# A change to a kernel

A Trainium2 kernel in Tile. Each change is traced through the code before it is run; then its result is given, and at the end why.

## The inputs

The reference program's inputs, by name, type and shape:

~~~text
x: float32 [1, 512, 512]
ctx_1024: float32 [1, 8192, 512]
itok_BxS_0_4095: int32 [1, 512]
itok_BxS2_1_4095: int32 [1, 8192]
L0_xattn_W_q: float32 [512, 512]
L0_xattn_b_q: float32 [512]
L0_xattn_W_kv: float32 [512, 1024]
L0_xattn_b_kv: float32 [1024]
L0_xattn_W_o: float32 [512, 512]
L0_xattn_b_o: float32 [512]
L0_attn_w_qkv: float32 [512, 1536]
L0_attn_w_o: float32 [512, 512]
L0_attn_log_scale: float32 [16]
L0_ffn_router_w: float32 [32, 512]
L0_ffn_router_bias: float32 [32]
L0_ffn_gate_w: float32 [32, 128, 512]
L0_ffn_up_w: float32 [32, 128, 512]
L0_ffn_down_w: float32 [32, 512, 128]
L0_ffn_sgate_w: float32 [512, 512]
L0_ffn_sup_w: float32 [512, 512]
L0_ffn_sdown_w: float32 [512, 512]
~~~

## The kernel

This version passes the check below. Parts that the changes do not touch are left out, as marked.

~~~python
import numpy as np
import concourse.bass as bass
import concourse.bacc as _bacc
import concourse.tile as tile
from concourse import mybir
from concourse.bass_utils import run_bass_kernel_spmd
F32 = mybir.dt.float32
F32R = mybir.dt.float32r
F16 = mybir.dt.float16
I32 = mybir.dt.int32
U32 = mybir.dt.uint32
AF = mybir.ActivationFunctionType
# ... lines 13 to 23 left out
E = 32
# ... lines 25 to 47 left out
NFLOAT = 8
NSLOT = E + NFLOAT
# ... lines 50 to 95 left out
        self.pool, self.bufs = pool, bufs
    def tile(self, shape, dtype, **kw):
        kw.setdefault("bufs", self.bufs)
        return self.pool.tile(shape, dtype, **kw)
class Kernel:
# ... lines 101 to 103 left out
    def pool(self, name, bufs=1, side="left", space=None):
# ... lines 105 to 132 left out
    def ln_stats(self, xs, pool):
# ... lines 134 to 145 left out
        for _ in range(4):
# ... lines 147 to 150 left out
    def lnT_chunk(self, c, xh, xl, x, pool, psum, tag, stats=None):
# ... lines 152 to 155 left out
        ps = psum.tile([128, 4, 128], F32, tag=tag, name="lnT")
        for kc in range(4):
            nc.tensor.transpose(ps[:, kc, :], xn[:, kc * 128:(kc + 1) * 128], self.ident)
# ... lines 159 to 167 left out
    def kpiece(self, c, kab, x, pool, w, bias, n=BT):
        hi, lo = c
        ps = pool.tile([128, 512], F32, tag="proj", name="kps")
        self.mm3(ps[:, :n], [(w[0][:, kc, x * 128:x * 128 + 128], w[1][:, kc, x * 128:x * 128 + 128],
                              hi[:, kc, :], lo[:, kc, :]) for kc in range(4)])
        self.nc.scalar.activation(kab[:, x // 2, x % 2, :], ps[:, :n], AF.Identity, bias=bias[:, x:x + 1])
    def krot(self, kab, cs, out, n=BT):
        for _ in self.krot_steps(kab, cs, out, n):
            pass
    def krot_steps(self, kab, cs, out, n=BT):
# ... lines 178 to 183 left out
        yield
        nc.vector.tensor_tensor(t2[:], kab[:], sin, ALU.mult)
        yield
        nc.vector.tensor_tensor(t1[:, :, 0, :], t1[:, :, 0, :], t2[:, :, 1, :], ALU.subtract)
        nc.vector.tensor_tensor(t1[:, :, 1, :], t1[:, :, 1, :], t2[:, :, 0, :], ALU.add)
        yield
# ... lines 190 to 208 left out
    def vpiece(self, c, cc, half, st):
# ... lines 210 to 212 left out
        ps, t = st[cc], slice(cc * 128, cc * 128 + 128)
        self.mm3(ps[:], [(hi[:, kc, t], lo[:, kc, t], self.wv[0][:, kc, :], self.wv[1][:, kc, :])
                         for kc in ((0, 1), (2, 3))[half]], start=half == 0, stop=half == 1)
        if half == 1:
            v = self.vpool.tile([128, 512], F32, tag="v", name="v", bufs=8)
            self.nc.scalar.copy(v[:], ps[:])
            st.setdefault("v", []).append(v)
# ... lines 220 to 265 left out
    def xattn(self):
# ... lines 267 to 276 left out
        with self.pool("pro") as pro, self.pool("prop", 4, space=PSUM) as prop:
            pos = pro.tile([128, 1280], I32, tag="s4", name="pos")
            nc.gpsimd.dma_start(pos[:, 0:768], t["ypos"][0:1, 0:768].to_broadcast([128, 768]))
            nc.gpsimd.dma_start(pos[:, 768:1280], t["xpos"].to_broadcast([128, 512]))
            x = []
            def load_x(c):
                x.append(pro.tile([128, 512], F32, tag="s0", name="x", bufs=4))
# ... lines 284 to 298 left out
            nc.vector.tensor_scalar(ang[:], pos[:], self.cst[:, C_FREQ:C_FREQ + 1], None, ALU.mult)
# ... lines 300 to 327 left out
            nc.sync.dma_start(qst[97:98, :, :], t["rows"][0:1, :].rearrange("o (h q) -> o h q", q=512))
            for k in ksts:
                nc.sync.dma_start(k[96:98, :, :], t["rows"][2:4, 0:4096].rearrange("o (h q) -> o h q", q=BT))
# ... lines 331 to 349 left out
        with self.pool("loop") as lp:
# ... lines 351 to 377 left out
            for b in range(nb):
# ... lines 379 to 395 left out
                for u in range(8):
# ... lines 397 to 424 left out
                    if has:
# ... lines 426 to 433 left out
                        if u >= 3:
                            next(steps, None)
# ... lines 436 to 477 left out
    def load_qkv(self, lo_eng=None, hi_eng=None):
        nc = self.nc
        self.wqkv = tuple(self.aw.tile([128, 4, 1536], F32R, name="wqkv" + s) for s in "hl")
        for kc in range(4):
            for s in range(3):
                raw = self.ow.tile([128, 1, 512], F32, tag="st", name="wqkv_raw", bufs=2)
                nc.sync.dma_start(raw[:, 0, :], self.t["wqkv"][:, kc, s * 512:s * 512 + 512])
                d = slice(s * 512, s * 512 + 512)
                self.split(self.wqkv[0][:, kc, d], self.wqkv[1][:, kc, d], raw[:, 0, :], lo_eng, hi_eng)
    def tables(self, pool):
        nc, t = self.nc, self.t
        pos = pool.tile([128, 1024], I32, tag="s3", name="cpos")
        for g in range(8):
            nc.gpsimd.dma_start(pos[16 * g:16 * g + 16, :], t["ypos"][g:g + 1, :].to_broadcast([16, 1024]))
        ang = pool.tile([128, 1024], F32, tag="s4", name="cang")
        nc.vector.tensor_scalar(ang[:], pos[:], self.cst[:, C_FREQ:C_FREQ + 1], None, ALU.mult)
# ... lines 494 to 512 left out
        ps = psum.tile([128, 512], F32, tag=tag, name="o")
# ... lines 514 to 520 left out
    def attn(self, gen):
# ... lines 522 to 526 left out
        at = atc.__enter__()
# ... lines 528 to 543 left out
        nc.sync.dma_start(qst[97:98, :, :], t["rows"][0:1, :].rearrange("o (h q) -> o h q", q=512))
        nc.sync.dma_start(kst[96:98, :, :], t["rows"][2:4, :].rearrange("o (h q) -> o h q", q=512))
# ... lines 546 to 549 left out
        with self.pool("atps", 2, space=PSUM) as psp:
# ... lines 551 to 554 left out
            for g in range(2):
# ... lines 556 to 558 left out
                for half in range(2):
                    tk = slice(half * 256, half * 256 + 256)
                    for w in range(2):
                        for ab in range(2):
                            o = w * 512 + (g * 2 + ab) * 128
                            self.mm3(ps[w][:, ab, tk], [(wh[:, kc, o:o + 128], wl[:, kc, o:o + 128],
                                                         xh[:, kc, tk], xl[:, kc, tk]) for kc in range(4)])
# ... lines 566 to 580 left out
            for c in range(4):
                ps = psp.tile([128, 512], F32, tag="o", name="v2ps")
                q = slice(c * 128, c * 128 + 128)
                self.mm3(ps[:], [(xh[:, kc, q], xl[:, kc, q], wh[:, kc, 1024:1536], wl[:, kc, 1024:1536])
                                 for kc in range(4)])
# ... lines 586 to 676 left out
    def xattn_general(self):
        tc, nc, t = self.tc, self.nc, self.t
        with (self.pool("gatt") as gp, self.pool("genp", 2, space=PSUM) as pp):
# ... lines 680 to 684 left out
            nc.sync.dma_start(kst[96:98, :, :], t["rows"][2:4, 0:4096].rearrange("o (h q) -> o h q", q=BT))
# ... lines 686 to 748 left out
            self.open_o("wo")
            self.load_qkv()
            self.OT = self.norm_split(pvo, pls, self.ow, pp, "proj", self.bv, None)
    def exp_exact(self, out, x, pool):
        nc = self.nc
        shp = list(x.shape)
        k = pool.tile(shp, F32, name="ex_k")
        r = pool.tile(shp, F32, name="ex_r")
        nc.vector.tensor_scalar(k[:], x[:], float(np.float32(1 / np.log(2.0))), MAGIC, ALU.mult, ALU.add)
        nc.vector.tensor_scalar(k[:], k[:], MAGIC, None, ALU.subtract)
        nc.vector.scalar_tensor_tensor(r[:], k[:], -LN2_HI, x[:], ALU.mult, ALU.add)
        nc.vector.scalar_tensor_tensor(r[:], k[:], -LN2_LO, r[:], ALU.mult, ALU.add)
        co = [1 / 5040, 1 / 720, 1 / 120, 1 / 24, 1 / 6, 0.5, 1.0]
        nc.vector.tensor_scalar(out[:], r[:], 1 / 40320, co[0], ALU.mult, ALU.add)
        for c in co[1:] + [1.0]:
            nc.vector.tensor_tensor(out[:], out[:], r[:], ALU.mult)
            nc.vector.tensor_scalar(out[:], out[:], c, None, ALU.add)
        nc.vector.tensor_scalar(k[:], k[:], 127.0, 8388608.0, ALU.add, ALU.mult)
        ki = pool.tile(shp, I32, name="ex_ki")
        nc.vector.tensor_copy(ki[:], k[:])
        nc.vector.tensor_tensor(out[:], out[:], ki[:].bitcast(F32), ALU.mult)
    def open_ring(self):
        self.rgc = self.pool("ring", side="right")
        self.rg = self.rgc.__enter__()
        self.ring = {}
        self.wq_next = 0
        for _ in range(RING):
            self.next_weights()
    def next_weights(self):
        i = self.wq_next
        if i >= len(ORDER):
            return
        self.wq_next += 1
        first = i % (RING + RING2) < RING
        w = (self.rg if first else self.rg2).tile([128, 3, 512], F32, tag="ew", name="ew",
                                                  bufs=RING if first else RING2)
        kind, e = ORDER[i]
        if kind == "f":
            self.nc.gpsimd.indirect_dma_start(
                w[:].rearrange("p i n -> p (i n)"), None, self.t["we"].rearrange("e p i n -> (e p) (i n)"),
                bass.IndirectOffsetOnAxis(ap=self.fidx[:, e:e + 1], axis=0))
        else:
            self.nc.sync.dma_start(w[:], self.t["we" if kind == "e" else "ws"][e])
        self.ring[kind, e] = w
    def moe(self):
        tc, nc, t = self.tc, self.nc, self.t
        x = self.x
        od = self.dpool.tile([NSLOT * 128, 512], F32, name="od")
        xd = self.dpool.tile([512, 512], F32, name="xd")
        IO = bass.IndirectOffsetOnAxis
        with self.pool("mo") as mo, self.pool("mop", 2, space=PSUM) as mp:
            rw = mo.tile([128, 4, 32], F32, name="rw")
            nc.sync.dma_start(rw[:], t["rw"])
            rb = mo.tile([128, 32], F32, name="rb")
            nc.sync.dma_start(rb[:], t["rb"].to_broadcast([128, 32]))
            rt = mo.tile([128, R_END], F16, name="rt")
            nc.sync.dma_start(rt[:], t["route"])
            xt = mo.tile([128, 4, 512], F32, name="xt3")
            lg = mo.tile([128, 4, 32], F32, name="lg")
            for c in range(4):
                q = slice(c * 128, c * 128 + 128)
                self.oproj_chunk(c, self.OT, self.wo, x[:, c, :], x[:, c, :], mp, "a")
                xn = mo.tile([128, 512], F32, tag="xn", name="xn3", bufs=2)
                mean, rstd = self.ln_stats([x[:, c, :]], mo)[0]
                nc.vector.tensor_scalar(xn[:], x[:, c, :], mean, rstd, ALU.subtract, ALU.mult)
                nc.sync.dma_start(xd[q, :], xn[:])
                ps = mp.tile([128, 4, 128], F32, tag="b", name="lnT3")
                for kc in range(4):
                    nc.tensor.transpose(ps[:, kc, :], xn[:, kc * 128:(kc + 1) * 128], self.ident)
                nc.scalar.copy(xt[:, :, q], ps[:])
                ps = mp.tile([128, 512], F32, tag="c", name="rps")
                for kc in range(4):
                    nc.tensor.matmul(ps[:, :32], xt[:, kc, q], rw[:, kc, :], start=kc == 0, stop=kc == 3)
                nc.vector.tensor_tensor(lg[:, c, :], ps[:, :32], rb[:], ALU.add)
            self.owc.__exit__(None, None, None)
            if "x2" in self.dbg:
                nc.sync.dma_start(self.dbg["x2"], x[:])
            rg2c = self.pool("ring2", side="right")
            self.rg2 = rg2c.__enter__()
            for _ in range(RING2):
# ... lines 829 to 842 stand in the diff
                nc.vector.tensor_tensor(h[:], h[:], gu[1][:], ALU.mult)
                return h
            def shared_down(k, h):
                w = self.ring["s", k]
                for c in range(4):
                    ps = mp.tile([128, 512], F32, tag="b", name="sd")
                    nc.tensor.matmul(ps[:], h[:, c * 128:c * 128 + 128], w[:, 2, :], start=True, stop=True)
                    nc.vector.tensor_tensor(x[:, c, :], x[:, c, :], ps[:], ALU.add)
                self.next_weights()
            B3 = [128, 4, 32]
            bc = lambda v: v.unsqueeze(2).to_broadcast(B3)
            sm = mo.tile([128, 3, 4], F32, name="sm")
            m8 = mo.tile([128, 4, 8], F32, name="m8")
            i8 = mo.tile([128, 4, 8], U32, name="i8")
            f8 = mo.tile([128, 4, 8], F32, name="f8")
            nc.vector.tensor_reduce(sm[:, 0, :], lg[:], AX.X, ALU.max)
            nc.vector.tensor_tensor(lg[:], lg[:], bc(sm[:, 0, :]), ALU.subtract)
            nc.scalar.activation(lg[:], lg[:], AF.Exp)
            nc.vector.tensor_reduce(sm[:, 1, :], lg[:], AX.X, ALU.add)
            nc.vector.reciprocal(sm[:, 1, :], sm[:, 1, :])
            nc.vector.tensor_tensor(lg[:], lg[:], bc(sm[:, 1, :]), ALU.mult)
            for c in range(4):
                nc.vector.max(m8[:, c, :], lg[:, c, :])
                nc.vector.max_index(i8[:, c, :], m8[:, c, :], lg[:, c, :])
            nc.vector.tensor_copy(f8[:], i8[:])
            oh = mo.tile([128, 4, 4, 32], F32, name="oh")
            iota = self.cst[:, C_IOTA:C_IOTA + 32]
            B4 = [128, 4, 4, 32]
            nc.vector.tensor_tensor(oh[:], iota.unsqueeze(1).unsqueeze(1).to_broadcast(B4),
                                    f8[:, :, 0:4].unsqueeze(3).to_broadcast(B4), ALU.is_equal)
            M = mo.tile([128, 4, 32], F32, name="M")
# ... lines 874 to 881 stand in the diff
            for c in range(4):
                for cc in range(c + 1):
                    nc.tensor.matmul(pos[:, c * 32:c * 32 + 32], lt if cc == c else ones, M16[:, cc, :],
# ... lines 885 to 891 stand in the diff
            slots = rt[:, R_SLOT:R_SLOT + 128]
            ixp = mp.tile([128, 512], F32, tag="c", name="ixp")
            idx = mo.tile([128, NSLOT], I32, name="idx")
            def onehot(s):
                o = mo.tile([128, 4, 128], F16, tag="o1", name="o1", bufs=4)
                for c in range(4):
                    src = P1[:, c, s:s + 1] if s < E else self.fl[:, c, s - E:s - E + 1]
                    nc.vector.tensor_scalar(o[:, c, :], slots, src, tok[:, c:c + 1], ALU.is_equal, ALU.mult)
                nc.vector.tensor_tensor(o[:, 0:2, :], o[:, 0:2, :], o[:, 2:4, :], ALU.add)
                nc.vector.tensor_tensor(o[:, 0, :], o[:, 0, :], o[:, 1, :], ALU.add)
                oht[s] = o
            def dispatch(i, n=1):
                for s in range(i, i + n):
                    nc.tensor.matmul(ixp[:, s:s + 1], oht[s][:, 0, :], ones[:, 0:1], start=True, stop=True)
                nc.vector.tensor_copy(idx[:, i:i + n], ixp[:, i:i + n])
                for s in range(i, i + n):
                    xg[s] = mo.tile([128, 512], F32, tag="xg", name="xg", bufs=4)
                    nc.gpsimd.indirect_dma_start(xg[s][:], None, xd[:], IO(ap=idx[:, s:s + 1], axis=0))
            def floats():
                pad = mo.tile([128, 2, 48], F32, name="pad")
# ... lines 912 to 969 stand in the diff
                ps = mp.tile([128, 4, 128], F32, tag="a", name="xTp")
                for kc in range(4):
                    nc.tensor.transpose(ps[:, kc, :], xg[i][:, kc * 128:kc * 128 + 128], self.ident)
                xT[i] = mo.tile([128, 4, 128], F32, tag="xT", name="xT", bufs=3)
                nc.scalar.copy(xT[i][:], ps[:])
            def wts(i):
                return self.ring[("e", i) if i < E else ("f", i - E)]
            def gateup(i):
                w = wts(i)
                ps = mp.tile([128, 2, 128], F32, tag="b", name="gu")
                for kc in range(4):
                    nc.tensor.matmul(ps[:], xT[i][:, kc, :], w[:, 0:2, kc * 128:kc * 128 + 128],
                                     start=kc == 0, stop=kc == 3)
                hh[i] = mo.tile([128, 128], F32, tag="hh", name="hh", bufs=2)
                nc.scalar.activation(hh[i][:], ps[:, 0, :], AF.Silu)
                nc.vector.tensor_tensor(hh[i][:], hh[i][:], ps[:, 1, :], ALU.mult)
            def htr(i):
                ps = mp.tile([128, 512], F32, tag="c", name="hTp")
                nc.tensor.transpose(ps[:, 0:128], hh[i][:], self.ident)
                hT[i] = mo.tile([128, 128], F32, tag="hT", name="hT", bufs=2)
                nc.vector.tensor_copy(hT[i][:], ps[:, 0:128])
            def down(i):
                ps = mp.tile([128, 512], F32, tag="d", name="dn")
                nc.tensor.matmul(ps[:], hT[i][:], wts(i)[:, 2, :], start=True, stop=True)
                o = mo.tile([128, 512], F32, tag="ot", name="ot", bufs=3)
# ... lines 995 to 1009 stand in the diff
            for i in range(NSLOT):
                gateup(i)
                if i + 2 < NSLOT:
# ... lines 1013 to 1035 stand in the diff
        self.rgc.__exit__(None, None, None)
        self.xpc.__exit__(None, None, None)
    def ffn(self):
        tc, nc, t = self.tc, self.nc, self.t
        x = self.x
        with (self.pool("ff") as ff, self.pool("ffw", 2) as fw,
              self.pool("ffp", 2, space=PSUM) as fp):
            xh = ff.tile([128, 4, 512], F32R, name="xh3")
            xl = ff.tile([128, 4, 512], F32R, name="xl3")
            self.oln(self.OT, self.wo, x, xh, xl, ff, fp)
            self.owc.__exit__(None, None, None)
            if "x2" in self.dbg:
                nc.sync.dma_start(self.dbg["x2"], x[:])
            rw = ff.tile([128, 4, 32], F32, name="rw")
            nc.sync.dma_start(rw[:], t["rw"])
            rb = ff.tile([128, 32], F32, name="rb")
            nc.sync.dma_start(rb[:], t["rb"].to_broadcast([128, 32]))
            xt = ff.tile([128, 4, 512], F32, name="xt3")
            nc.vector.tensor_tensor(xt[:], xh[:].bitcast(F32), xl[:].bitcast(F32), ALU.add)
            W = ff.tile([128, 4, 32], F32, name="W")
            wd = self.dpool.tile([32, 512], F32, tag="wd", name="wd")
            wt = ff.tile([32, 512], F32, name="wt")
            for c in range(4):
                q = slice(c * 128, c * 128 + 128)
                ps = fp.tile([128, 512], F32, tag="tr", name="rps")
                for kc in range(4):
                    nc.tensor.matmul(ps[:, :32], xt[:, kc, q], rw[:, kc, :], start=kc == 0, stop=kc == 3)
                lg = ff.tile([128, 32], F32, tag="lg", name="lg", bufs=2)
                nc.vector.tensor_tensor(lg[:], ps[:, :32], rb[:], ALU.add)
                m8 = ff.tile([128, 8], F32, tag="m8", name="m8", bufs=2)
                i8 = ff.tile([128, 8], U32, tag="i8", name="i8", bufs=2)
                f8 = ff.tile([128, 8], F32, tag="f8", name="f8", bufs=2)
                sm = ff.tile([128, 4], F32, tag="sm", name="sm", bufs=2)
                nc.vector.tensor_reduce(sm[:, 0:1], lg[:], AX.X, ALU.max)
                nc.vector.tensor_scalar(sm[:, 0:1], sm[:, 0:1], -1.0, None, ALU.mult)
                ex = ff.tile([128, 32], F32, tag="ex", name="ex", bufs=2)
                nc.scalar.activation(ex[:], lg[:], AF.Exp, bias=sm[:, 0:1], accum_out=sm[:, 1:2])
                nc.vector.reciprocal(sm[:, 1:2], sm[:, 1:2])
                nc.vector.tensor_scalar(ex[:], ex[:], sm[:, 1:2], None, ALU.mult)
                nc.vector.max(m8[:], ex[:])
                nc.vector.max_index(i8[:], m8[:], ex[:])
                nc.vector.tensor_copy(f8[:], i8[:])
                nc.vector.tensor_reduce(sm[:, 2:3], m8[:, 0:4], AX.X, ALU.add)
                nc.vector.tensor_scalar(sm[:, 2:3], sm[:, 2:3], 1e-12, None, ALU.max)
                nc.vector.reciprocal(sm[:, 2:3], sm[:, 2:3])
                nc.vector.tensor_scalar(m8[:, 0:4], m8[:, 0:4], sm[:, 2:3], None, ALU.mult)
                iota = self.cst[:, C_IOTA:C_IOTA + 32]
                tmp = ff.tile([128, 32], F32, tag="tmp", name="tmp", bufs=2)
                for k in range(4):
                    dst = W[:, c, :] if k == 0 else tmp[:]
                    nc.vector.tensor_scalar(dst, iota, f8[:, k:k + 1], m8[:, k:k + 1], ALU.is_equal, ALU.mult)
                    if k:
                        nc.vector.tensor_tensor(W[:, c, :], W[:, c, :], tmp[:], ALU.add)
                ps = fp.tile([128, 512], F32, tag="tr", name="wtps")
                nc.tensor.transpose(ps[0:32, 0:128], W[:, c, :], self.ident)
                nc.scalar.copy(wt[:, q], ps[0:32, 0:128])
            nc.sync.dma_start(wd[:], wt[:])
            foc = self.pool("ffo", space=PSUM)
            fo = foc.__enter__()
            outs = [fo.tile([128, 512], F32, name=f"fo{c}") for c in range(4)]
            for e in range(-4, E):
                first, last = e == -4, e == E - 1
                wgt = fw.tile([128, 3, 512], F32, tag="ew", name="ew")
                nc.sync.dma_start(wgt[:], t["we"][e] if e >= 0 else t["ws"][e + 4])
                wh = fw.tile([128, 3, 512], F32R, tag="ewh", name="ewh")
                wl = fw.tile([128, 3, 512], F32R, tag="ewl", name="ewl")
                for i in range(3):
                    self.split(wh[:, i, :], wl[:, i, :], wgt[:, i, :])
                gu = []
                for i in range(2):
                    ps = fp.tile([128, 512], F32, tag="tr" if i else "o", name="gu")
                    self.mm3(ps[:], [(wh[:, i, kc * 128:kc * 128 + 128], wl[:, i, kc * 128:kc * 128 + 128],
                                      xh[:, kc, :], xl[:, kc, :]) for kc in range(4)])
                    gu.append(ps)
                sg = fw.tile([128, 512], F32, tag="sg", name="sg")
                nc.scalar.activation(sg[:], gu[0][:], AF.Silu)
                hh = fw.tile([128, 512], F32, tag="hh", name="hh")
                nc.vector.tensor_tensor(hh[:], gu[1][:], sg[:], ALU.mult)
                if e >= 0:
                    wb = fw.tile([128, 512], F32, tag="wb", name="wb")
# ... lines 1116 to 1136 left out
def layout(x, ctx_1024, itok_BxS_0_4095, itok_BxS2_1_4095, L0_xattn_W_q, L0_xattn_b_q, L0_xattn_W_kv,
# ... lines 1138 to 1144 left out
    sg, su, sd = (a(v).reshape(-1, 512) for v in (L0_ffn_sgate_w, L0_ffn_sup_w, L0_ffn_sdown_w))
# ... lines 1146 to 1148 left out
    ws = np.stack([ex(sg.reshape(4, 128, 512)), ex(su.reshape(4, 128, 512)), sd.T.reshape(4, 128, 512)], 2)
    return {
        "cst": _consts(), "cst2": _consts2(), "rows": _rows(), "mask": _mask(), "route": _route(),
# ... lines 1152 to 1176 left out
~~~

## The check

Each version is built for the chip and then run in the instruction-level simulator with its race detector on. The run must end, and the outputs must be finite and agree with the reference within bounds. A version can fail by a data race, a semaphore race, a deadlock, NaN or inf, wrong values, a read of memory that it has not written, or a refusal by the build. The simulator fills memory that was never written with NaN and refuses most reads of bytes that still belong to an earlier tile. Tile gives a tile its slot at its first write; tiles of one tag take their slots in the order in which the code first writes them, while other ready work may be reordered; a deadlock over slots is found when the kernel is built. The race detector takes semaphore waits and drains, with what follows from them, as order. Queue order serves between TensorE's matmuls and transposes, except in the row-tile case below; on another engine it does not order a compute instruction's write after an earlier compute instruction's read, whatever the distance. It also counts as data races, when nothing orders them, two engines on one PSUM bank and 32-partition quadrant, reads included; two matmuls from different row tiles of one tiling mode into one bank and quadrant; and two Pool instructions in which different Q7 cores both read or both write the same 16 partitions, the cores being counted from each operand's start partition. A wait on an engine's compute instruction covers its earlier compute instructions. Most reads of SBUF or PSUM bytes last written under another tensor's name are refused, padding included.

## Change 1, to the kernel above

~~~diff
--- before.py
+++ after.py
@@ -829,14 +829,13 @@
                 self.next_weights()
             order = tc.manual_schedule()
             order.__enter__()
-            def shared_up(k):
+            def shared_up(k, i):
                 w = self.ring["s", k]
-                gu = [mp.tile([128, 512], F32, tag="a", name="sg"), mp.tile([128, 512], F32, tag="a", name="su")]
-                for i in range(2):
-                    for kc in range(4):
-                        nc.tensor.matmul(gu[i][:], w[:, i, kc * 128:kc * 128 + 128], xt[:, kc, :],
-                                         start=kc == 0, stop=kc == 3)
-                return gu
+                ps = mp.tile([128, 512], F32, tag="a", name="sgu")
+                for kc in range(4):
+                    nc.tensor.matmul(ps[:], w[:, i, kc * 128:kc * 128 + 128], xt[:, kc, :],
+                                     start=kc == 0, stop=kc == 3)
+                return ps
             def shared_h(gu):
                 h = mo.tile([128, 512], F32, tag="sh", name="sh", bufs=2)
                 nc.scalar.activation(h[:], gu[0][:], AF.Silu)
@@ -874,8 +873,7 @@
             nc.vector.tensor_reduce(M[:], oh[:].rearrange("p c k e -> p c e k"), AX.X, ALU.add)
             M16 = mo.tile([128, 4, 32], F16, name="M16")
             nc.vector.tensor_copy(M16[:], M[:])
-            gu = shared_up(0)
-            h0 = shared_h(gu)
+            gu0 = [shared_up(0, 0)]
             pos = mp.tile([128, 512], F32, tag="c", name="pos")
             cnt = pos[:, 128:160]
             ones, lt = rt[:, R_ONE:R_ONE + 128], rt[:, R_LT:R_LT + 128]
@@ -885,7 +883,10 @@
                                      start=cc == 0, stop=cc == c)
             for c in range(4):
                 nc.tensor.matmul(cnt, ones, M16[:, c, :], start=c == 0, stop=c == 3)
-            posv = pos[:, 0:128].rearrange("p (c e) -> p c e", e=32)
+            psb = mo.tile([128, 160], F32, name="psb")
+            nc.vector.tensor_copy(psb[:], pos[:, 0:160])
+            cnt = psb[:, 128:160]
+            posv = psb[:, 0:128].rearrange("p (c e) -> p c e", e=32)
             P1 = mo.tile([128, 4, 32], F32, name="P1")
             nc.vector.scalar_tensor_tensor(P1[:], posv, 1.0, M[:], ALU.add, ALU.mult)
             tok = self.cst[:, C_TOK:C_TOK + 4]
@@ -912,58 +913,86 @@
                 nc.gpsimd.memset(pad[:], 0.0)
                 X = mo.tile([128, 4, 32], F32, name="X")
                 xx, base, ba = X[:, 0, :], X[:, 1, :], X[:, 2, :]
+                yield
                 nc.vector.tensor_scalar(xx, cnt, 128.5, None, ALU.is_gt)
                 for v in (256.5, 384.5):
                     nc.vector.scalar_tensor_tensor(xx, cnt, v, xx, ALU.is_gt, ALU.add)
+                yield
                 nc.vector.tensor_copy(pad[:, 0, 16:48], xx)
                 a = 0
                 for sh in (1, 2, 4, 8, 16):
                     nc.vector.tensor_tensor(pad[:, 1 - a, 16:48], pad[:, a, 16:48], pad[:, a, 16 - sh:48 - sh], ALU.add)
                     a = 1 - a
                 incl = pad[:, a, 16:48]
+                yield
                 nc.vector.tensor_scalar(self.good[:, 2:3], incl[:, 31:32], NFLOAT + 0.5, None, ALU.is_lt)
+                yield
                 nc.vector.tensor_tensor(base, incl, xx, ALU.subtract)
+                yield
                 nc.vector.scalar_tensor_tensor(ba, base, 128.0, self.cst[:, C_ALT:C_ALT + 32], ALU.mult, ALU.add)
                 slot = mo.tile([128, 4, 32], F32, name="slot")
+                yield
                 nc.vector.scalar_tensor_tensor(slot[:], posv, 127.5, ba.unsqueeze(1).to_broadcast(B3),
                                                ALU.is_gt, ALU.mult)
+                yield
                 nc.vector.tensor_tensor(slot[:], slot[:], posv, ALU.add)
                 e128 = X[:, 3, :]
+                yield
                 nc.vector.tensor_scalar(e128, iota, 128.0, None, ALU.mult)
+                yield
                 nc.vector.tensor_tensor(slot[:], slot[:], e128.unsqueeze(1).to_broadcast(B3), ALU.add)
                 EF = mo.tile([128, NFLOAT, 32], F32, name="EF")
                 E2 = mo.tile([128, NFLOAT, 32], F32, name="E2")
                 F3 = [128, NFLOAT, 32]
                 fn = iota[:, 0:NFLOAT].unsqueeze(2).to_broadcast(F3)
+                yield
                 nc.vector.tensor_tensor(EF[:], base.unsqueeze(1).to_broadcast(F3), fn, ALU.is_le)
+                yield
                 nc.vector.tensor_tensor(E2[:], incl.unsqueeze(1).to_broadcast(F3), fn, ALU.is_gt)
+                yield
                 nc.vector.tensor_tensor(EF[:], EF[:], E2[:], ALU.mult)
+                yield
                 nc.vector.tensor_tensor(E2[:], EF[:], e128.unsqueeze(1).to_broadcast(F3), ALU.mult)
                 fi = mo.tile([128, 2, NFLOAT], F32, name="fi")
+                yield
                 nc.vector.tensor_reduce(fi[:, 0, :], E2[:], AX.X, ALU.add)
                 self.fidx = mo.tile([128, NFLOAT], I32, name="fidx")
+                yield
                 nc.vector.tensor_scalar(self.fidx[:], fi[:, 0, :], self.cst[:, C_PART:C_PART + 1], None, ALU.add)
+                yield
                 nc.vector.tensor_scalar(fi[:, 1, :], iota[:, 0:NFLOAT], 128.0, 128.0 * E, ALU.mult, ALU.add)
                 sl1 = mo.tile([128, 4, 32], F32, name="sl1")
+                yield
                 nc.vector.scalar_tensor_tensor(sl1[:], slot[:], 1.0, M[:], ALU.add, ALU.mult)
                 tmp = mo.tile([128, 4, NFLOAT, 32], F32, name="ftmp")
                 F4 = [128, 4, NFLOAT, 32]
+                yield
                 nc.vector.tensor_tensor(tmp[:], sl1[:].unsqueeze(2).to_broadcast(F4),
                                         EF[:].unsqueeze(1).to_broadcast(F4), ALU.mult)
                 self.fl = mo.tile([128, 4, NFLOAT], F32, name="fl")
+                yield
                 nc.vector.tensor_reduce(self.fl[:], tmp[:], AX.X, ALU.add)
+                yield
                 nc.vector.tensor_tensor(self.fl[:], self.fl[:],
                                         fi[:, 1:2, :].to_broadcast([128, 4, NFLOAT]), ALU.subtract)
                 tm = tmp[:, :, 0:4, :]
+                yield
                 nc.vector.tensor_tensor(tm, oh[:], slot[:].unsqueeze(2).to_broadcast(B4), ALU.mult)
                 gs = mo.tile([128, 4, 4], F32, name="gslot")
+                yield
                 nc.vector.tensor_reduce(gs[:], tm, AX.X, ALU.add)
+                yield
                 nc.vector.tensor_scalar(gs[:], gs[:], 0.0, NSLOT * 128.0 - 1, ALU.max, ALU.min)
                 self.gidx = mo.tile([128, 4, 4], I32, name="gidx")
+                yield
                 nc.vector.tensor_copy(self.gidx[:], gs[:])
+                yield
                 nc.vector.tensor_reduce(sm[:, 2, :], m8[:, :, 0:4], AX.X, ALU.add)
+                yield
                 nc.vector.tensor_scalar(sm[:, 2, :], sm[:, 2, :], 1e-12, None, ALU.max)
+                yield
                 nc.vector.reciprocal(sm[:, 2, :], sm[:, 2, :])
+                yield
                 nc.vector.tensor_tensor(m8[:], m8[:], sm[:, 2, :].unsqueeze(2).to_broadcast([128, 4, 8]), ALU.mult)
             oht, xg, xT, hh, hT = {}, {}, {}, {}, {}
             def transp(i):
@@ -995,15 +1024,19 @@
                 nc.scalar.copy(o[:], ps[:])
                 nc.sync.dma_start(od[i * 128:i * 128 + 128, :], o[:])
                 self.next_weights()
-            for i in range(4):
-                onehot(i)
+            later = floats()
+            gu0.append(shared_up(0, 1))
+            onehot(0)
+            h0 = shared_h(gu0)
+            onehot(1)
             dispatch(0, 2)
             shared_down(0, h0)
+            onehot(2)
+            onehot(3)
             dispatch(2, 2)
             onehot(4)
-            gu = shared_up(1)
-            floats()
-            h1 = shared_h(gu)
+            gu1 = [shared_up(1, 0), shared_up(1, 1)]
+            h1 = shared_h(gu1)
             transp(0)
             transp(1)
             shared_down(1, h1)
@@ -1013,23 +1046,36 @@
                     transp(i + 2)
                 if i + 4 < NSLOT:
                     dispatch(i + 4)
-                if i + 5 < NSLOT:
-                    onehot(i + 5)
                 if i:
                     down(i - 1)
                 htr(i)
+                if i + 5 < NSLOT:
+                    onehot(i + 5)
+                for _ in range(6):
+                    next(later, None)
             down(NSLOT - 1)
             gk = {}
-            for c in range(4):
+            def rows(c):
                 for k in range(4):
                     gk[c, k] = mo.tile([128, 512], F32, tag="gk", name="gk", bufs=8)
                     nc.gpsimd.indirect_dma_start(gk[c, k][:], None, od[:], IO(ap=self.gidx[:, c, k:k + 1], axis=0))
-            for k in (2, 3):
-                shared_down(k, shared_h(shared_up(k)))
-            for c in range(4):
+            def combine(c):
                 for k in range(4):
                     nc.vector.scalar_tensor_tensor(x[:, c, :], gk[c, k][:], m8[:, c, k:k + 1], x[:, c, :],
                                                    ALU.mult, ALU.add)
+            rows(0)
+            rows(1)
+            h2 = shared_h([shared_up(2, 0), shared_up(2, 1)])
+            combine(0)
+            rows(2)
+            shared_down(2, h2)
+            combine(1)
+            rows(3)
+            h3 = shared_h([shared_up(3, 0), shared_up(3, 1)])
+            combine(2)
+            combine(3)
+            shared_down(3, h3)
+            for c in range(4):
                 nc.sync.dma_start(t["out"][c * 128:c * 128 + 128, :], x[:, c, :])
             order.__exit__(None, None, None)
             rg2c.__exit__(None, None, None)
~~~

### Trace

1. Hunks in the diff's order.
 - `shared_up(k, i)`: one tag "a" PSUM tile per call instead of two.
 - `gu0 = [shared_up(0, 0)]` replaces the whole shared_up(0) and its `shared_h`.
 - `psb` [128,160] F32 in `mo`: copy of `pos[:, 0:160]`; `cnt` and `posv` now name it.
 - `floats()` gains `yield` lines and becomes a generator.
 - Prologue: `later = floats()`, with onehot, dispatch and shared_up reordered.
 - Loop: `onehot(i + 5)` moves behind `htr(i)`; six `next(later, None)` calls per trip.
 - Tail: `rows`, `combine` and shared experts 2 and 3 interleaved (tags gk bufs 8, sh bufs 2, a, b).

2. Tag "a" (2 bufs). Could the split `shared_up` deadlock on slots? First writes run `sgu`(0,0), then `sgu`(0,1), with no other "a" tile between them. `h0 = shared_h(gu0)` reads both before `sgu`(1,0) is written. `shared_h(gu1)` comes before `transp(0)`, whose `xTp` is also "a". At most two are live, and each request follows the readers it needs. The accumulation is four matmuls with `start=kc == 0` into a separate bank per call, so no group clears another's bits.

3. `pos` and `psb`. The four c groups write columns 0:128, and the cnt matmuls write `pos[:, 128:160]`. At that call `cnt` is still the PSUM slice, because the rebinding stands below. Does the copy read an unwritten column? 4*32 + 32 = 160, exactly the copied width. Groups run one after another in TensorE order; a later `start` clears bits of the bank but leaves data, as the Trainium skill states in its PSUM page. Finished columns therefore survive.

4. Tag "c" (2 bufs): `pos`, `ixp`, then `hTp` per trip. `ixp` lives until the last dispatch, i+4 = 39. If `pos` were still read by the deferred pieces, `hTp` of trip 0 would need a third slot. The closure sees the rebound names: `xx` from `cnt` and `slot` from `posv` both read `psb`. The last reader of `pos` is thus the `tensor_copy` into `psb`, ahead of everything later. `htr(0)` finds that slot free; `hTp` 1 waits only for `hT[0]`'s copy. This closes.

5. Operand legality. `psb` is SBUF F32 from partition 0; `P1` reads psb and M, both from partition 0, so no quadrant mismatch arises. `slot` reads psb with `slot` or `ba`, also partition 0. The PSUM source of the copy is a single tensor input on VectorE, which is allowed. Growth is 640 bytes per partition; the total cannot be formed from the printed lines.

6. Generator timing. Call 1 executes memset of pad and creates X. Counting yields: 1 before `xx`, 2 before the pad copy, 3 good, 4 base, 5 ba, 6 slot, 7 slot add, 8 e128, 9 slot, 10 EF, 11 E2, 12 EF product, 13 E2 product, 14 reduce, 15 fidx write. `self.fidx` is hence written in call 16, in trip 2 (calls 13 to 18). The remaining yields: fi[1], sl1, tmp, fl reduce, fl subtract, tm, gs reduce, clamp, gidx, sm reduce, max, reciprocal, m8 product: 28 in all. The last piece runs on call 29, in trip 4 (calls 25 to 30). Later `next` calls return None.

7. Who reads these results first? `onehot(s)` takes `self.fl` for s >= 32, first at i = 27; the `self.fl` subtraction is in call 20, trip 3. `self.gidx` and the scaled `m8` are read after the loop. Could `next_weights` reach an "f" entry before trip 2 ends? ORDER and the ring sizes are left out. By then the calls are RING + RING2 from the start, two from shared_down, and down(0), down(1): RING + RING2 + 4. Every "e" weight is consumed ahead of any "f" in the gateup order, and a tile costs 6 KiB per partition; if ORDER follows that consumption, "f" begins past 32 entries, which would take at least 28 ring tiles, 168 KiB. No printed line points to so early an entry.

8. Shared scratch in the pieces. `oh`, `M` and `lg` are not rewritten after. `tmp` is reduced into `fl` before `tm` overwrites it, in the unchanged relative order. `sm[:, 2, :]` has no other user in between. Tile tracks these reads and writes, so same-engine hazards get semaphores.

9. onehot slots, "o1" bufs 4. Prologue: 0 and 1, dispatch(0,2), 2 and 3, dispatch(2,2), then 4. Only after 0's matmul does 4 need a slot. Trip 0: dispatch(4) reads oht[4], then onehot(5). Trip 20: dispatch(24) reads oht[24], made in trip 19. Trip 34: onehot(39), and trip 35 dispatches 39. No key is missing.

10. "xg" bufs 4: dispatch(4) in trip 0 follows transp(0), transp(1), transp(2), so xg[0] is released. "xT" bufs 3: xT[2] takes the third slot, xT[3] in trip 1 follows gateup(0). "hh" and "hT" bufs 2 retain down(i-1) before htr(i).

11. Tail. rows(0) and rows(1) fill 8 gk slots. combine(0) is traced before rows(2), combine(1) before rows(3). Is there a cycle? Pool's rows(2) waits for combine(0), which waits for gathers of rows(0), issued earlier, and on VectorE for the h2 multiply, which needs only TensorE and ScalarE. None awaits rows(2). The gathers read `od`, with all 40 blocks written by `down(0)` to `down(39)`, tracked by Tile.

12. Tail weights and sums. shared_up(2,0), (2,1) precede shared_down(2), and shared_down(2) precedes expert 3. h2 and h3 use two "sh" slots. Each x[:, c, :] receives all four gathered rows and both shared terms before the output DMAs; only the fp32 addition order differs. The gate m8 was normalised in trip 4.

13. Weighing: the riskiest new accesses are the deferred fidx/fl/gidx reads, closed by calls 16, 20 and 26 or so preceding trip 27 and the tail, and the "c" slot, closed by `nc.vector.tensor_copy(psb[:], pos[:, 0:160])`. What stays unseen is ORDER and the SBUF total. The forecast is a pass.

Verdict before the run: it passes the check (chance of passing: 86 in 100).

### Result

The version passed the check.

## Why change 1 passed

A near version deadlocked:

~~~text
DeadlockException: Deadlock detected!
Tile hTp_10649 (needed by I-10650, InstMatmult from kernel.py::1014) is waiting for a slot of tag 'c' of pool 'mop' (bufs=2); all of that tag's slots are held by ixp_10506, pos_10489.
If the tiles on a line above must be live at the same time, raise bufs= for their tag or give some of them another tag.
  line 1215, in kernel: with tile.TileContext(nc) as tc:
~~~

From that version to this one:

~~~diff
--- before.py
+++ after.py
@@ -884,5 +884,8 @@
             for c in range(4):
                 nc.tensor.matmul(cnt, ones, M16[:, c, :], start=c == 0, stop=c == 3)
-            posv = pos[:, 0:128].rearrange("p (c e) -> p c e", e=32)
+            psb = mo.tile([128, 160], F32, name="psb")
+            nc.vector.tensor_copy(psb[:], pos[:, 0:160])
+            cnt = psb[:, 128:160]
+            posv = psb[:, 0:128].rearrange("p (c e) -> p c e", e=32)
             P1 = mo.tile([128, 4, 32], F32, name="P1")
             nc.vector.scalar_tensor_tensor(P1[:], posv, 1.0, M[:], ALU.add, ALU.mult)
~~~

The easiest place to break was tag "c" of pool `mop`, with two slots. `ixp` holds one through the last `dispatch`. The change turns `floats()` into a generator, and its first `next(later, None)` stands after `htr(0)` in trip 0. Its pieces read `cnt` in the second call and `posv` in the seventh and eighth. Were these still views of `pos`, that tile could not be released before `hTp` of trip 0 needed a slot.

The near version did exactly this: the message has `hTp` waiting while "all of that tag's slots are held by ixp_10506, pos_10489". It differs only in lacking `psb`. Here `nc.vector.tensor_copy(psb[:], pos[:, 0:160])` is the last reader of `pos`, and `cnt` and `posv` are rebound to SBUF before the generator first reads them. `P1` reads `psb` as well.

In the kernel before the change, `floats()` ran whole before the loop, so `pos` was finished before the first `hTp`. The deciding rule comes from the code and the message: a slot is free for a tag's next tile only when no instruction that the order pinned by `tc.manual_schedule()` holds behind that tile still reads its holder. The near version yields no program, so nothing would reach a chip.

The trace in hindsight. The forecast was right, and step 4 decided it: it named `hTp` of trip 0 needing "a third slot" and the copy that frees one. Step 7 is false in "call 20": the `self.fl` subtraction follows the 20th yield, so it runs in call 21, still trip 3. Step 13 repeats 20 and gives "26 or so" for `gidx`, which is call 25. Step 7's "at least 28 ring tiles" is also off: an "f" at entry 32 needs 33 calls, so 29 tiles or 174 KiB. That bound rests on the left-out ORDER. The pass settles the open doubts over the first "f" weight and SBUF space.

To carry over. When work that reads a PSUM tile is deferred past later tiles of the same tag, count the tag's live tiles at the first later write, and if they would exceed its `bufs`, raise `bufs=`, give some of them another tag, or check that a copy to SBUF, with the closure's names rebound to it, ends the old tile's life first.
